# A change to a kernel

A Trainium2 kernel in raw Bass. Each change is traced through the code before it is run; then its result is given, and at the end why.

## The inputs

From the reference program:

~~~python
kernel_name = 'mk_audio_tower_d2_tok_audfeat512_r4_128af0'
~~~

The reference program's inputs, by name, type and shape:

~~~text
x: float32 [64, 125, 128]
L0_tok_Wl: float32 [124, 128]
L0_tok_bl: float32 [124]
L0_tok_bias: float32 [128]
L0_tok_Wc: float32 [512, 128, 31]
L0_tok_bc: float32 [512]
L0_tok_W2: float32 [128, 512]
L0_tok_b2: float32 [128]
L0_attn_wq: complex64 [8, 16, 16]
L0_attn_wk: complex64 [8, 16, 16]
L0_attn_wv: complex64 [8, 16, 16]
L0_attn_w1: complex64 [128, 128]
L0_attn_w2: complex64 [128, 128]
L0_attn_gn_scale: float32 [128]
L0_attn_gn_bias: float32 [128]
L0_ffn_Wg: float32 [128, 8]
L0_ffn_W1: float32 [8, 128, 512]
L0_ffn_b1: float32 [8, 512]
L0_ffn_W2: float32 [8, 512, 128]
L0_ffn_b2: float32 [8, 128]
L1_attn_Wq: float32 [128, 512]
L1_attn_Wkv: float32 [128, 1024]
L1_attn_Wo: float32 [512, 128]
L1_attn_mu: float32 [2, 8, 64]
L1_attn_gamma: float32 [128]
L1_attn_beta: float32 [128]
L1_ffn_gate_w: float32 [128, 16]
L1_ffn_gate_b: float32 [16]
L1_ffn_shared_w1: float32 [128, 192]
L1_ffn_shared_b1: float32 [192]
L1_ffn_shared_w2: float32 [96, 128]
L1_ffn_shared_b2: float32 [128]
L1_ffn_shared_act: float32 [5]
L1_ffn_expert_w1: float32 [16, 128, 192]
L1_ffn_expert_b1: float32 [16, 192]
L1_ffn_expert_w2: float32 [16, 96, 128]
L1_ffn_expert_b2: float32 [16, 128]
L1_ffn_expert_act: float32 [16, 5]
~~~

## The kernel

This version passes the check below. Parts that the changes do not touch are left out, as marked.

~~~python
import math
from contextlib import ExitStack
import numpy as np
import concourse.bass as bass
from concourse import mybir
F32 = mybir.dt.float32
F32R = mybir.dt.float32r
ALU = mybir.AluOpType
ACT = mybir.ActivationFunctionType
AX = mybir.AxisListType
NB, T, C = 64, 125, 128
KT, HK = 31, 4
HALF = (KT - 1) // 2
HID = 512
NO = HID // 128
S = T - KT + 1
SP = S + 1
GB = 4
NG = NB // GB
N = GB * SP
# ... lines 21 to 26 left out
E1, FI = 16, 96
# ... lines 28 to 41 left out
        def sb(name, shape, dt=F32):
            return ctx.enter_context(nc.sbuf_tensor("a_" + name, shape, dt))
        def pb(name):
            return ctx.enter_context(nc.psum_tensor("a_" + name, [128, 512], F32))
        def sem(name):
            signals.append(ctx.enter_context(nc.semaphore("a_" + name)))
            return signals[-1]
# ... lines 49 to 65 left out
        w2 = sb("w2", [128, NO, 128])
# ... lines 67 to 492 left out
class Layernorm:
    def __init__(self, nc, ctx, signals, name, ident, eps, p_t, p_x, rows=SP, tiles=GB):
        def sb(n, shape):
            return ctx.enter_context(nc.sbuf_tensor(f"{name}_{n}", shape, F32))
        def sem(n):
            signals.append(ctx.enter_context(nc.semaphore(f"{name}_{n}")))
            return signals[-1]
        self.nc, self.ident, self.eps, self.p_t, self.p_x, self.rows, self.tiles = nc, ident, eps, p_t, p_x, rows, tiles
        self.hg = sb("hg", [128, tiles * rows])
        self.stats = sb("stats", [rows, tiles, 6])
        self.mv = sb("mv", [rows, tiles, 2])
        self.var = sb("var", [rows, tiles])
        self.rstd = sb("rstd", [rows, tiles])
        self.power = sb("power", [rows, tiles])
        self.xn = sb("xn", [rows, tiles, 128])
        self.xT = sb("xT", [128, tiles * rows])
        self.s_hg, self.s_t1, self.s_stats, self.s_mv = sem("hg"), sem("to_rows"), sem("stats"), sem("mean_var")
        self.s_held = sem("dve_waits")
        self.s_var, self.s_rstd, self.s_xn, self.s_t2, self.s_xT = (
            sem("var_eps"), sem("rstd"), sem("xn"), sem("to_columns"), sem("xT"))
    def copy_in(self, dve, g, src, view=lambda ap: ap):
        dve.wait_ge(self.s_t1, g)
        self.nc.vector.tensor_copy(view(self.hg[:, :]), src).then_inc(self.s_hg, 1)
# ... lines 516 to 522 left out
    def statistics(self, dve, g, rows=None):
# ... lines 524 to 536 left out
    def inverse_root(self, pool, g):
        pool.wait_ge(self.s_var, g + 1)
        self.nc.gpsimd.tensor_tensor(self.rstd[:, :], self.var[:, :], self.power[:, :], ALU.pow).then_inc(self.s_rstd, 1)
    def normalise(self, dve, g):
        v = self.nc.vector
        dve.wait_ge(self.s_rstd, g + 1)
        dve.wait_ge(self.s_t2, g)
        for n in range(self.tiles):
            last = v.tensor_scalar(self.xn[:, n, :], self.p_t[0:self.rows, n * 128:(n + 1) * 128], self.mv[:, n, 0:1],
                                   self.rstd[:, n:n + 1], ALU.subtract, ALU.mult)
        last.then_inc(self.s_xn, 1)
# ... lines 548 to 553 left out
    def copy_out(self, act, g, to=None):
        act.wait_ge(self.s_t2, g + 1)
        self.nc.scalar.copy((self.xT if to is None else to)[:, :], self.p_x[:, 0:self.tiles * self.rows]).then_inc(self.s_xT, 1)
def phase_retention(nc, w, hT, ident):
    signals = []
    with ExitStack() as ctx:
        def sb(name, shape, dt=F32):
            return ctx.enter_context(nc.sbuf_tensor("b_" + name, shape, dt))
        def pb(name):
            return ctx.enter_context(nc.psum_tensor("b_" + name, [128, 512], F32))
        def sem(name):
            signals.append(ctx.enter_context(nc.semaphore("b_" + name)))
            return signals[-1]
# ... lines 567 to 573 left out
        w2 = sb("w2", [128, 128])
        gn = sb("gn", [128, 2])
        power = sb("power", [SP, GB * RH])
        xT = [sb(f"xT{i}", [128, N]) for i in range(2)]
        tq = [sb(f"tq{i}", [128, GB, 4, SP]) for i in range(2)]
        val = [sb(f"val{i}", [SP, GB, 2, NJ, 2, 2 * RD]) for i in range(2)]
        gate = [sb(f"gate{i}", [128, N]) for i in range(2)]
# ... lines 581 to 592 left out
        p_t, p_y = pb("p_t"), pb("p_y")
        p_p = [pb("p_p0"), pb("p_p1")]
        p_s = [pb(f"p_s{j}") for j in range(NJ)]
        ln = Layernorm(nc, ctx, signals, "b_ln", ident, LN_EPS, p_t, p_t)
        s_const, s_neg, s_fold, s_sw, s_zero = sem("const"), sem("negated"), sem("folded"), sem("score_w"), sem("zero")
# ... lines 598 to 604 left out
        NQ = 4
# ... lines 606 to 608 left out
        def groups(eng, body):
            body(0, 0)
            body(1, 1)
            with eng.Fori(1, NG // 2 - 1) as pair:
                body(2 * pair, 0)
                body(2 * pair + 1, 1)
            for g in range(NG - 2, NG + 2):
                body(g, g % 2)
# ... lines 617 to 625 left out
        def _(pe):
# ... lines 627 to 646 left out
            def combine(g, s, n):
                pe.wait_ge(s_sm, (g * GB + n + 1) * NJ)
                if n == 0 and exists(g - 1):
                    pe.wait_ge(s_yT, g)
                for i in range(4):
                    for j in range(NJ):
                        last = nc.tensor.matmul(p_y[32 * j:32 * j + 32, n * SP:(n + 1) * SP],
                                                val[s][:, n, i % 2, j, i // 2, :], sm[n % 2][:, j, i * SP:(i + 1) * SP],
                                                start=(i == 0), stop=(i == 3), skip_group_check=True)
                last.then_inc(s_y, 1)
# ... lines 657 to 698 left out
            def body(g, s):
                here, after = exists(g), exists(g + 1)
# ... lines 701 to 754 left out
            def body(g, s):
                if exists(g - 1):
                    act.wait_ge(s_y, g * GB)
                    if exists(g - 2):
                        act.wait_ge(s_ytok, g - 1)
                    nc.scalar.copy(y_T[:, :], p_y[:, 0:N]).then_inc(s_yT, 1)
                    act.wait_ge(s_yc, g)
                    nc.scalar.activation(ysq[:, :, :], yc[:, :, :], ACT.Square).then_inc(s_ysq, 1)
                if exists(g + 1):
                    copy_x(g + 1, 1 - s)
                if exists(g):
                    act.wait_ge(s_gate, g + 1)
                    if exists(g - 2):
                        act.wait_ge(s_prod, g - 1)
                    nc.scalar.activation(gate[s][:, :], p_p[0][:, 0:N], ACT.Silu).then_inc(s_gatec, 1)
                if exists(g + 1):
                    copy_projections(g + 1, 1 - s)
# ... lines 772 to 780 left out
            def body(g, s):
                if exists(g + 1):
                    ln.inverse_root(pool, g + 1)
                if exists(g - 1):
                    pool.wait_ge(s_yve, g)
                    nc.gpsimd.tensor_tensor(yrs[:, :], yve[:, :], power[:, :], ALU.pow).then_inc(s_yrs, 1)
            groups(pool, body)
        @block.vector
        def _(dve):
# ... lines 790 to 846 left out
            def body(g, s):
                here, after = exists(g), exists(g + 1)
# ... lines 849 to 874 left out
def phase_first_mixture(nc, w, hT, ident):
    N, ROWS, NG = WIDE, 128, NB * SP // WIDE
    signals = []
    with ExitStack() as ctx:
        def sb(name, shape, dt=F32):
            return ctx.enter_context(nc.sbuf_tensor("c_" + name, shape, dt))
        def pb(name):
            return ctx.enter_context(nc.psum_tensor("c_" + name, [128, 512], F32))
        def sem(name):
            signals.append(ctx.enter_context(nc.semaphore("c_" + name)))
            return signals[-1]
        NQ = E0 * NF
        SLOTS, LAG = 4, 6
# ... lines 888 to 891 left out
        w2 = sb("w2", [128, NQ, 128])
        b1 = sb("b1", [128, NQ])
# ... lines 894 to 898 left out
        x_hi = [sb(f"x_hi{i}", [128, N], F32R) for i in range(2)]
# ... lines 900 to 908 left out
        both = [sb(f"both{i}", [128, N]) for i in range(SLOTS)]
        p_h = [pb(f"p_h{i}") for i in range(SLOTS)]
        p_o = [pb(f"p_o{i}") for i in range(2)]
        p_t, p_b = pb("p_t"), pb("p_b")
        ln = Layernorm(nc, ctx, signals, "c_ln", ident, LN_EPS, p_t, p_t, rows=ROWS)
        s_const, s_w1in, s_w2in, s_w1hi, s_split = sem("const"), sem("w1_in"), sem("w2_in"), sem("w1_hi"), sem("w1_split")
        s_xhi, s_xlo, s_route, s_top, s_gap, s_odds, s_total, s_first, s_share = (
            sem("x_hi"), sem("x_lo"), sem("gate_logits"), sem("top"), sem("gap"), sem("odds"), sem("total"),
            sem("first_share"), sem("share"))
        s_bc, s_bcc = sem("share_rows"), sem("shares")
        s_up, s_sc, s_ge, s_bo, s_down = sem("up"), sem("scaled"), sem("gelu"), sem("both"), sem("down")
        s_h, s_set, s_b2, s_b2b = sem("h"), sem("set"), sem("b2_sum"), sem("b2_both")
        h_flat = hT[:, :, :].rearrange("p n s -> p (n s)")
        block = ctx.enter_context(nc.Block())
        def groups(eng, body):
            body(0, 0, False, True)
            with eng.Fori(0, NG // 2 - 1) as pair:
                body(2 * pair + 1, 1, True, True)
                body(2 * pair + 2, 0, True, True)
            body(NG - 1, 1, True, False)
# ... lines 929 to 936 left out
        def _(pe):
# ... lines 938 to 944 left out
            def spread(g):
# ... lines 946 to 954 left out
            def up(g, q, s):
# ... lines 956 to 960 left out
            def down(g, q, s):
                pe.wait_ge(s_bo, NQ * g + q + 1 + SLOTS)
                nc.tensor.matmul(p_o[s][:, 0:N], w2[:, q, :], both[q % SLOTS][:, :], start=(q == 0),
                                 stop=(q == NQ - 1)).then_inc(s_down, 1)
# ... lines 965 to 996 left out
        def _(act):
# ... lines 998 to 1005 left out
            def body(g, s, before, after):
                for q in range(NQ):
                    act.wait_ge(s_sc, NQ * g + q + 1 + SLOTS)
                    act.wait_ge(s_bo, NQ * g + q + 1)
                    nc.scalar.activation(hid[q % SLOTS][:, :, :], scaled[q % SLOTS][:, :, :], ACT.Gelu,
                                         bias=b1[:, q:q + 1]).then_inc(s_ge, 1)
                    if after:
                        if q == 12:
                            ln.copy_out(act, g + 1)
                        if q == 24:
                            copy_shares(g + 1, 1 - s)
# ... lines 1017 to 1020 left out
        def _(pool):
# ... lines 1022 to 1025 left out
            def exp_gap(g):
                pool.wait_ge(s_gap, g + 1)
                nc.gpsimd.tensor_tensor(odds[:, :], euler[:, :], gap[:, :], ALU.pow).then_inc(s_odds, 1)
            def body(g, s, before, after):
                for q in range(NQ):
                    pool.wait_ge(s_ge, NQ * g + q + 1 + SLOTS)
                    pool.wait_ge(s_down, NQ * g + q + 1)
                    nc.gpsimd.tensor_tensor(both[q % SLOTS][:, :], hid[q % SLOTS][:, 0, :], hid[q % SLOTS][:, 1, :],
                                            ALU.add).then_inc(s_bo, 1)
                    if after:
                        if q == 6:
                            ln.inverse_root(pool, g + 1)
                        if q == 17:
                            exp_gap(g + 1)
# ... lines 1040 to 1043 left out
        def _(dve):
# ... lines 1045 to 1070 left out
            def scale(g, q, s):
# ... lines 1072 to 1120 left out
def phase_attention(nc, w, hT, ident):
    signals = []
    with ExitStack() as ctx:
        def sb(name, shape, dt=F32):
            return ctx.enter_context(nc.sbuf_tensor("d_" + name, shape, dt))
        def pb(name, shape=(128, 512)):
            return ctx.enter_context(nc.psum_tensor("d_" + name, list(shape), F32))
        def sem(name):
            signals.append(ctx.enter_context(nc.semaphore("d_" + name)))
            return signals[-1]
# ... lines 1131 to 1133 left out
        NT = PB // 2
# ... lines 1135 to 1165 left out
        p_t, p_w, p_pt, p_v = pb("p_t"), pb("p_w"), pb("p_pt"), pb("p_v")
        ln1 = Layernorm(nc, ctx, signals, "d_ln1", ident, LN_EPS, p_t, p_t, rows=128, tiles=NT)
        ln2 = Layernorm(nc, ctx, signals, "d_ln2", ident, LN_EPS, p_w, p_w, rows=128, tiles=NT)
        s_const, s_set, s_proj, s_q, s_k, s_v = (
# ... lines 1170 to 1317 left out
        def _(act):
# ... lines 1319 to 1328 left out
            def key_squares(g, s, t):
# ... lines 1330 to 1333 left out
                for out in (k_sq[t][:, :, :, :, :], k_sq_hi[s][:, b, :, :, :]):
                    for k in range(KINDS):
                        last = nc.scalar.activation(out[:, :, :, k, :].rearrange("p b h j -> p (b h) j"),
                                                    kk[s][:, b, :, k, :].rearrange("p b h j -> p (b h) j"), ACT.Square,
                                                    scale=1.0 if k == 0 else 3.0 ** -0.5)
                last.then_inc(s_ksq, 1)
            def values_out(g, s):
                if exists(g - 2):
                    act.wait_ge(s_pv, NT * (g - 1))
                for t in range(NT):
                    act.wait_ge(s_proj, 10 * g + 9 + t)
                    nc.scalar.copy(val[s][:, t, :], p_p[t][:, :]).then_inc(s_v, 1)
# ... lines 1346 to 1350 left out
            def relu(g, t):
                act.wait_ge(s_s, NT * g + t + 1)
                ps = p_s[:, :, :].rearrange("p b (h k j) -> p (b h) k j", h=NHP, k=KINDS)
                nc.scalar.activation(r0[t][:, :, :, :].rearrange("p b h j -> p (b h) j"), ps[:, :, 0, :], ACT.Relu,
                                     scale=-1.0).then_inc(s_r0, 1)
            def exp(g, t):
                act.wait_ge(s_shift, NT * g + t + 1)
                nc.scalar.activation(dist[t][:, :, :, :], dist[t][:, :, :, :], ACT.Exp, scale=-SCALE).then_inc(s_exp, 1)
            def probs_out(g, t):
# ... lines 1360 to 1363 left out
                nc.scalar.copy(probT[:, :, :], p_pt[:, :].rearrange("p (h i) -> p h i", h=NHP)).then_inc(s_ptc, 1)
# ... lines 1365 to 1404 left out
            act.wait_ge(s_set, 4)
# ... lines 1406 to 1413 left out
        def _(pool):
            nc.gpsimd.memset(ln1.power[:, :], -0.5).then_inc(s_set, 1)
            nc.gpsimd.memset(ln2.power[:, :], -0.5).then_inc(s_set, 1)
            for q in q_bd:
                nc.gpsimd.memset(q[:, :, :, :], 0.0).then_inc(s_set, 1)
            pool.wait_ge(s_set, 4)
            ln1.inverse_root(pool, 0)
            ln1.inverse_root(pool, 1)
            def body(g, s):
                if exists(g + 2):
                    ln1.inverse_root(pool, g + 2)
                if exists(g - 1):
                    ln2.inverse_root(pool, g - 1)
            steps(pool, body)
        @block.vector
        def _(dve):
# ... lines 1430 to 1443 left out
            def distances(g, t):
# ... lines 1445 to 1447 left out
                v.scalar_tensor_tensor(flat(dist[t][:, :, :, :]), ps[:, :, 1, :], -1.0, flat(r0[t][:, :, :, :]),
                                       ALU.mult, ALU.min).then_inc(s_dist, 1)
            def shift(g, t):
# ... lines 1451 to 1456 left out
                v.scalar_tensor_tensor(flat(dist[t][:, :, :, :]), flat(dist[t][:, :, :, :]), 0.0, rowwise(d_low[t][:, :, :]),
                                       ALU.max, ALU.subtract).then_inc(s_shift, 1)
            def probabilities(g, t):
                i = NT * g + t
                dve.wait_ge(s_exp, i + 1)
                v.tensor_reduce(p_sum[t][:, :, :], dist[t][:, :, :, :], AX.X, ALU.add).then_inc(s_sum, 1)
                dve.wait_ge(s_sum, i + 1)
                v.reciprocal(p_inv[t][:, :, :], p_sum[t][:, :, :]).then_inc(s_inv, 1)
# ... lines 1465 to 1470 left out
            def residual(g, s):
# ... lines 1472 to 1475 left out
                v.tensor_tensor(ln2.hg[:, :], p_w[:, 0:M], x_res[s][:, :], ALU.add).then_inc(ln2.s_hg, 1)
            def low_k(g, s, t):
# ... lines 1478 to 1480 left out
                v.tensor_tensor(k_sq_lo[s][:, b, :, :, :].rearrange(flat_k), k_sq[t][:, :, :, :, :].rearrange(flat_k),
                                k_sq_hi[s][:, b, :, :, :].rearrange(flat_k).bitcast(F32), ALU.subtract).then_inc(s_lo, 1)
            def keep(g, s):
# ... lines 1484 to 1486 left out
                v.tensor_copy(x_res[s][:, :], ln1.xT[:, :]).then_inc(s_res, 1)
            def store_h(g):
                dve.wait_ge(ln2.s_t2, g + 1)
                v.tensor_scalar(y2[:, :], p_w[:, 0:M], gb[:, 0:1], gb[:, 1:2], ALU.mult, ALU.add).then_inc(s_y2, 1)
                dve.wait_ge(s_y2, g + 1)
                at = columns(g)
                v.tensor_tensor(at, by_position(y2[:, :]), at, ALU.add).then_inc(s_h, 1)
# ... lines 1494 to 1534 left out
            dve.wait_ge(s_const, CONST)
# ... lines 1536 to 1546 left out
def phase_second_mixture(nc, w, hT, ident, out):
    N, ROWS, NG = WIDE, 128, NB * SP // WIDE
    WN, WS = WIDE // 32, 32
    signals = []
    with ExitStack() as ctx:
        def sb(name, shape, dt=F32):
            return ctx.enter_context(nc.sbuf_tensor("e_" + name, shape, dt))
        def pb(name):
            return ctx.enter_context(nc.psum_tensor("e_" + name, [128, 512], F32))
        def sem(name):
            signals.append(ctx.enter_context(nc.semaphore("e_" + name)))
            return signals[-1]
        NE = E1 + 1
        NT = E1 * FI // 128 + 1
        rows_of = [128] * (NT - 1) + [FI]
        LAG = 4
# ... lines 1563 to 1568 stand in the diff
        w2 = sb("w2", [128, NT, 128])
        b1 = sb("b1", [128, 2, NT])
        b2 = sb("b2", [NE, 128])
# ... lines 1572 to 1585 stand in the diff
        logit = sb("logit", [ROWS, GB, E1])
        top = sb("top", [ROWS, GB, 8])
        want1 = sb("want1", [ROWS, GB, 8])
        want2 = sb("want2", [ROWS, GB, 8])
        less1 = sb("less1", [ROWS, GB, E1])
        less2 = sb("less2", [ROWS, GB, E1])
        hot1 = sb("hot1", [ROWS, GB, E1])
        hot2 = sb("hot2", [ROWS, GB, E1])
        part1 = sb("part1", [ROWS, GB, E1])
        part2 = sb("part2", [ROWS, GB, E1])
        cw = sb("cw", [ROWS, GB, E1])
        gap = sb("gap", [ROWS, GB])
        odds = sb("odds", [ROWS, GB])
# ... lines 1599 to 1609 stand in the diff
        o_col = sb("o_col", [128, N])
        o_tok = [sb(f"o_tok{i}", [ROWS, GB, C]) for i in range(2)]
        p_g, p_u, p_c = [[pb(f"p_{k}{i}") for i in range(2)] for k in "guc"]
        p_o, p_t = pb("p_o"), pb("p_t")
        ln = Layernorm(nc, ctx, signals, "e_ln", ident, LN_EPS, p_t, p_t, rows=ROWS)
# ... lines 1615 to 1629 stand in the diff
        def tokens(g):
            r, nb = g // (NB // WN), g % (NB // WN)
# ... lines 1632 to 1658 stand in the diff
                    sp.dma_start(dst.rearrange("n s c -> s n c"), o_tok[s][b * WS:b * WS + count, :, :])\
                        .then_inc(s_out[s], 16)
            for g in range(NG):
                store(g, g % 2)
            for s in range(2):
                sp.wait_ge(s_out[s], 16 * PARTS * (NG // 2))
# ... lines 1665 to 1672 stand in the diff
                    last = nc.tensor.matmul(p_t[0:ROWS, n * E1:(n + 1) * E1], ln.xT[:, n * ROWS:(n + 1) * ROWS], wg[:, :],
                                            start=True, stop=True, skip_group_check=True)
                last.then_inc(s_route, 1)
            def turn_weights(g):
                pe.wait_ge(s_cw, g + 1)
                for n in range(GB):
                    last = nc.tensor.transpose(p_t[0:E1, n * ROWS:(n + 1) * ROWS], cw[:, n, :], ident[0:ROWS, 0:ROWS])
                last.then_inc(s_cwt, 1)
            def turn_out(g):
                pe.wait_ge(s_ocol, g + 1)
                for n in range(GB):
                    last = nc.tensor.transpose(p_t[0:ROWS, n * 128:(n + 1) * 128], o_col[:, n * ROWS:(n + 1) * ROWS],
# ... lines 1685 to 1711 stand in the diff
                for e in range(NT):
# ... lines 1713 to 1727 stand in the diff
                        if e == 7:
                            route(g + 1)
                        if e == 10:
                            pe.wait_ge(s_logit, g + 2)
# ... lines 1732 to 1814 stand in the diff
            nc.gpsimd.memset(euler[:, :], math.e).then_inc(s_set, 1)
# ... lines 1816 to 1850 stand in the diff
            def held(eng=dve):
                eng.sem_inc(ln.s_held, 1)
            def choose(g):
                dve.wait_ge(s_route, g + 1)
                v.tensor_tensor(logit[:, :, :], p_t[0:ROWS, 0:GB * E1].rearrange("s (n e) -> s n e", n=GB),
                                gate_b[:, :].unsqueeze(1).to_broadcast([ROWS, GB, E1]), ALU.add).then_inc(s_logit, 1)
# ... lines 1857 to 1862 left out
                v.tensor_tensor(gap[:, :], top[:, :, 1], top[:, :, 0], ALU.subtract).then_inc(s_gap, 1)
# ... lines 1864 to 1874 left out
            def weigh(g):
                wide = [ROWS, GB, E1]
                dve.wait_ge(s_odds, g + 1)
                v.tensor_scalar(total[:, :], odds[:, :], 1.0, None, ALU.add).then_inc(s_total, 1)
                dve.wait_ge(s_total, g + 1)
                v.reciprocal(share[:, 0, :], total[:, :]).then_inc(s_first, 1)
                dve.wait_ge(s_first, g + 1)
                v.tensor_tensor(share[:, 1, :], share[:, 0, :], odds[:, :], ALU.mult).then_inc(s_share, 1)
                dve.wait_ge(s_share, g + 1)
                dve.wait_ge(s_hot, g + 1)
                v.tensor_tensor(part1[:, :, :], hot1[:, :, :], share[:, 0, :].unsqueeze(2).to_broadcast(wide), ALU.mult)
                v.tensor_tensor(part2[:, :, :], hot2[:, :, :], share[:, 1, :].unsqueeze(2).to_broadcast(wide), ALU.mult)\
                    .then_inc(s_parts, 1)
# ... lines 1888 to 1943 stand in the diff
            for i, part in enumerate((slice(0, NT // 2), slice(NT // 2, NT))):
                v.tensor_copy(w1_hi[:, part, :, :], w1[:, part, :, :]).then_inc(s_w1hi, 1)
# ... lines 1946 to 1981 stand in the diff
    d = {}
    X = f(x["x"])
    d["xT"] = f(X.transpose(2, 0, 1))
# ... lines 1985 to 1989 left out
    turns = 2.0 * np.pi * np.arange(T)[:, None] * np.arange(1, NFQ + 1)[None, :] / T
    waves = np.ones((T, NF2))
    waves[:, 1::2], waves[:, 2::2] = np.cos(turns), np.sin(turns)
    d["dft_t"] = f(waves.astype(np.float32))
# ... lines 1994 to 1997 left out
    back = waves[0:SP].T * (2.0 / T)
# ... lines 1999 to 2033 left out
    d["q_rows"] = f(np.broadcast_to(np.repeat([-0.5, -1.5], 64).astype(np.float32), (128, 128)))
    stacked = {n: np.concatenate([x["L1_ffn_expert_" + n], np.asarray(x["L1_ffn_shared_" + n])[None]])
               for n in ("w1", "b1", "w2", "b2", "act")}
    d["eWg"], d["egb"] = f(x["L1_ffn_gate_w"]), f(x["L1_ffn_gate_b"])
    tiles = E1 * FI // 128 + 1
    def hidden_rows(a):
        flat = a.reshape(-1, *a.shape[2:])
        flat = np.concatenate([flat, np.zeros((tiles * 128 - len(flat), *flat.shape[1:]), a.dtype)])
        return flat.reshape(tiles, 128, *flat.shape[1:]).swapaxes(0, 1)
    units = stacked["w1"].reshape(E1 + 1, C, FI, 2).transpose(0, 2, 3, 1)
    d["eW1"] = f(hidden_rows(units).transpose(3, 1, 2, 0))
    d["eb1"] = f(hidden_rows(stacked["b1"].reshape(E1 + 1, FI, 2)).transpose(0, 2, 1))
# ... lines 2046 to 2054 stand in the diff
    with nc.sbuf_tensor("hT", [C, NB, SP], F32) as hT, nc.sbuf_tensor("identity", [128, 128], F32) as ident:
        phase_token_mixer(nc, w, hT, ident)
        phase_retention(nc, w, hT, ident)
        phase_first_mixture(nc, w, hT, ident)
# ... lines 2059 to 2071 left out
~~~

## The check

Each version is built for the chip and then run in the instruction-level simulator with its race detector on. The run must end, and the outputs must be finite and agree with the reference within bounds. A version can fail by a data race, a semaphore race, a deadlock, NaN or inf, wrong values, a read of memory that it has not written, or a refusal by the build. The simulator fills memory that was never written with NaN and refuses most reads of bytes that still belong to an earlier tile. The race detector takes semaphore waits and drains, with what follows from them, as order. Queue order serves between TensorE's matmuls and transposes, except in the row-tile case below; on another engine it does not order a compute instruction's write after an earlier compute instruction's read, whatever the distance. It also counts as data races, when nothing orders them, two engines on one PSUM bank and 32-partition quadrant, reads included; two matmuls from different row tiles of one tiling mode into one bank and quadrant; and two Pool instructions in which different Q7 cores both read or both write the same 16 partitions, the cores being counted from each operand's start partition. A wait on an engine's compute instruction covers its earlier compute instructions. Most reads of SBUF or PSUM bytes last written under another tensor's name are refused, padding included.

## Change 1, to the kernel above

~~~diff
--- before.py
+++ after.py
@@ -1563,6 +1563,8 @@
         RING = 4
         FAR = 3.0e38
         PARTS = ROWS // WS
+        CR, LO = 48, 32
+        SMALLEST = 2.0 ** -40
         w1 = sb("w1", [128, NT, 2, 128])
         w1_hi = sb("w1_hi", [128, NT, 2, 128], F32R)
         w1_lo = sb("w1_lo", [128, NT, 2, 128], F32R)
@@ -1572,14 +1574,24 @@
         wg = sb("wg", [128, E1])
         gate_b = sb("gate_b", [ROWS, E1])
         par = sb("par", [128, 5, NT])
+        exp_par = sb("exp_par", [E1, 2])
         scale_e = sb("scale_e", [E1, 1])
+        tiny_e = sb("tiny_e", [E1, 1])
+        inv_e = sb("inv_e", [E1, 1])
+        inv_shared = sb("inv_shared", [128, 1])
+        tiny = sb("tiny", [128, NT])
+        slope = sb("slope", [128, NT])
+        slope_b = sb("slope_b", [128, NT])
+        shared_scale = sb("shared_scale", [128, 1])
+        lift = sb("lift", [128, NT])
+        mean_rstd = sb("mean_rstd", [ROWS, GB])
         raw_abs = sb("raw_abs", [128, 2, NT])
         raw_exp = sb("raw_exp", [128, 2, NT])
         raw_pos = sb("raw_pos", [128, 2, NT])
         clamp = sb("clamp", [128, 2, NT])
         clamp_neg = sb("clamp_neg", [128, 2, NT])
-        sel = sb("sel", [E1, NT - 1, 128])
-        sel_r = sb("sel_r", [E1, NT - 1, 128], F32R)
+        sel = sb("sel", [CR, NT - 1, 128])
+        sel_r = sb("sel_r", [CR, NT - 1, 128], F32R)
         euler = sb("euler", [ROWS, GB])
         x_hi = [sb(f"x_hi{i}", [128, N], F32R) for i in range(2)]
         x_lo = [sb(f"x_lo{i}", [128, N], F32R) for i in range(2)]
@@ -1599,11 +1611,9 @@
         total = sb("total", [ROWS, GB])
         share = sb("share", [ROWS, 2, GB])
         cwT = sb("cwT", [NE, N])
-        c_hi = [sb(f"c_hi{i}", [E1, N], F32R) for i in range(2)]
-        c_lo = [sb(f"c_lo{i}", [E1, N], F32R) for i in range(2)]
+        c_both = [sb(f"c_both{i}", [CR, N], F32R) for i in range(2)]
         gate = [sb(f"gate{i}", [128, N]) for i in range(RING)]
         up = [sb(f"up{i}", [128, N]) for i in range(RING)]
-        sig = [sb(f"sig{i}", [128, N]) for i in range(RING)]
         swish = [sb(f"swish{i}", [128, N]) for i in range(RING)]
         upw = [sb(f"upw{i}", [128, N]) for i in range(RING)]
         act_t = [sb(f"act_t{i}", [128, N]) for i in range(RING)]
@@ -1615,15 +1625,15 @@
         s_const, s_w1in, s_w1hi, s_split, s_set, s_sel = (
             sem("const"), sem("w1_in"), sem("w1_hi"), sem("w1_split"), sem("set"), sem("sel"))
         s_par, s_clamp, s_clipup = sem("par"), sem("clamp"), sem("clipped_up")
+        s_nmr, s_ready, s_slope = sem("mean_rstd"), sem("scales"), sem("slope")
         s_xhi, s_xlo, s_route, s_logit, s_top, s_want, s_gap, s_less, s_hot, s_odds = (
             sem("x_hi"), sem("x_lo"), sem("gate_logits"), sem("logit"), sem("top"), sem("want"), sem("gap"), sem("less"),
             sem("hot"), sem("odds"))
         s_total, s_first, s_share, s_parts, s_cw, s_cwt, s_cwT, s_chi, s_clo = (
             sem("total"), sem("first_share"), sem("share"), sem("parts"), sem("cw"), sem("cwT_made"), sem("cwT"),
             sem("c_hi"), sem("c_lo"))
-        s_mm, s_lin, s_clip, s_sig, s_sw, s_upw, s_act, s_down = (
-            sem("up_products"), sem("biased"), sem("clipped"), sem("sigmoid"), sem("swish"), sem("weighted_up"),
-            sem("activated"), sem("down"))
+        s_mm, s_clip, s_sw, s_upw, s_act, s_down = (
+            sem("up_products"), sem("clipped_gate"), sem("swish"), sem("weighted_up"), sem("activated"), sem("down"))
         s_ocol, s_ot, s_otok = sem("out_columns"), sem("out_rows"), sem("out_tokens")
         s_out = [sem("stored0"), sem("stored1")]
         block = ctx.enter_context(nc.Block())
@@ -1632,27 +1642,20 @@
             return hT[:, nb * WN:(nb + 1) * WN, r * WS:(r + 1) * WS]
         def as_tokens(ap):
             return ap.rearrange("p (n s) -> p n s", n=WN)
-        def groups(eng, body):
-            for g in range(NG):
-                body(g, g % 2, g > 0, g < NG - 1)
-        def slot(s, e):
-            return (s * NT + e) % 2
-        def ring(s, e):
-            return (s * NT + e) % RING
-        def back(s, e):
-            return 2 if s == 0 and e < 2 else RING
+        def step(g, e):
+            return NT * g + e
         @block.sync
         def _(sp):
             for dst, src in ((wg[:, :], w["eWg"]), (b1[:, :, :], w["eb1"]), (b2[:, :], w["eb2"]),
                              (gate_b[:, :], w["egb"].partition_broadcast(ROWS)), (w2[:, :, :], w["eW2"]),
                              (par[:, :, :], w["epar"]), (sel[:, :, :], w["sel"])):
                 sp.dma_start(dst, src).then_inc(s_const, 16)
-            sp.dma_start(scale_e[:, :], w["escale"]).then_inc(s_const, 16)
+            sp.dma_start(exp_par[:, :], w["escale"]).then_inc(s_const, 16)
             sp.dma_start(w1[:, :, :, :], w["eW1"]).then_inc(s_w1in, 16)
             def store(g, s):
                 r, nb = g // (NB // WN), g % (NB // WN)
                 count = min(WS, S - r * WS)
-                sp.wait_ge(s_otok, g + 2)
+                sp.wait_ge(s_otok, g + 1)
                 for b in range(PARTS):
                     first = nb * WN + b
                     dst = out[first:first + PARTS * (GB - 1) + 1:PARTS, r * WS:r * WS + count, :]
@@ -1665,8 +1668,6 @@
         CONST = 16 * 8
         @block.tensor
         def _(pe):
-            pe.sem_inc(s_down, RING)
-            pe.sem_inc(s_ot, 1)
             def route(g):
                 pe.wait_ge(ln.s_xT, g + 1)
                 for n in range(GB):
@@ -1685,27 +1686,29 @@
                                                ident[:, :])
                 last.then_inc(s_ot, 1)
             def ups(g, s, e):
-                k, rows = slot(s, e), rows_of[e]
-                pe.wait_ge(s_lin, NT * g + e + 1)
-                for j, bank in enumerate((p_g[k], p_u[k])):
+                k, rows = step(g, e), rows_of[e]
+                if k >= 2:
+                    pe.wait_ge(s_clipup, k - 1)
+                for j, bank in enumerate((p_g[k % 2], p_u[k % 2])):
                     o = bank[0:rows, 0:N]
                     nc.tensor.matmul(o, w1_hi[:, e, j, 0:rows], x_hi[s][:, :], start=True, stop=False)
                     nc.tensor.matmul(o, w1_hi[:, e, j, 0:rows], x_lo[s][:, :], start=False, stop=False)
                     last = nc.tensor.matmul(o, w1_lo[:, e, j, 0:rows], x_hi[s][:, :], start=False, stop=True)
                 if e < NT - 1:
-                    pe.wait_ge(s_upw, NT * g + e + 1)
-                    o = p_c[k][:, 0:N]
-                    nc.tensor.matmul(o, sel_r[:, e, :], c_hi[s][:, :], start=True, stop=False)
-                    last = nc.tensor.matmul(o, sel_r[:, e, :], c_lo[s][:, :], start=False, stop=True)
+                    if k >= 2:
+                        pe.wait_ge(s_upw, k - 1)
+                    last = nc.tensor.matmul(p_c[k % 2][:, 0:N], sel_r[:, e, :], c_both[s][:, :], start=True, stop=True)
                 last.then_inc(s_mm, 1)
-            def down(g, s, e):
+            def down(g, e):
+                k = step(g, e)
                 if e == 0:
-                    pe.wait_ge(s_ocol, g)
+                    if g > 0:
+                        pe.wait_ge(s_ocol, g)
                     pe.wait_ge(s_cwT, g + 1)
                     nc.tensor.matmul(p_o[:, 0:N], b2[:, :], cwT[:, :], start=True, stop=False)
-                pe.wait_ge(s_act, NT * g + e + 1 + RING)
-                nc.tensor.matmul(p_o[:, 0:N], w2[0:rows_of[e], e, :], act_t[ring(s, e)][0:rows_of[e], :], start=False, stop=e == NT - 1)\
-                    .then_inc(s_down, 1)
+                pe.wait_ge(s_act, k + 1)
+                nc.tensor.matmul(p_o[:, 0:N], w2[0:rows_of[e], e, :], act_t[k % RING][0:rows_of[e], :], start=False,
+                                 stop=e == NT - 1).then_inc(s_down, 1)
             def body(g, s, before, after):
                 pe.wait_ge(s_xlo, g + 1)
                 pe.wait_ge(s_clo, g + 1)
@@ -1713,15 +1716,15 @@
                     ups(g, s, e)
                     if e < LAG:
                         if before:
-                            down(g - 1, 1 - s, NT - LAG + e)
+                            down(g - 1, NT - LAG + e)
                     elif e > LAG:
                         if e == LAG + 1:
-                            down(g, s, 0)
-                        down(g, s, e - LAG)
+                            down(g, 0)
+                        down(g, e - LAG)
                     if after:
                         if e == 1:
                             if before:
-                                pe.wait_ge(s_otok, g)
+                                pe.wait_ge(s_otok, g - 1)
                             ln.to_rows(pe, g + 1)
                         if e == 5:
                             ln.to_columns(pe, g + 1)
@@ -1732,83 +1735,88 @@
                             turn_weights(g + 1)
                     if e == NT - 1 and before:
                         if after:
-                            pe.wait_ge(s_cwT, g + 2)
+                            pe.wait_ge(s_chi, g + 2)
+                            pe.wait_ge(s_clo, g + 2)
                         turn_out(g - 1)
             ln.to_rows(pe, 0)
             ln.to_columns(pe, 0)
             pe.wait_ge(s_const, CONST)
             route(0)
             turn_weights(0)
-            pe.wait_ge(s_cwT, 1)
             pe.wait_ge(s_split, 2)
             pe.wait_ge(s_sel, 1)
-            groups(pe, body)
+            for g in range(NG):
+                body(g, g % 2, g > 0, g < NG - 1)
             for e in range(NT - LAG, NT):
-                down(NG - 1, 1, e)
+                down(NG - 1, e)
             turn_out(NG - 1)
         @block.scalar
         def _(act):
-            act.sem_inc(s_lin, 2)
-            act.sem_inc(s_otok, 1)
             def turn_copy(g):
                 act.wait_ge(s_cwt, g + 1)
-                if not (isinstance(g, int) and g == 0):
-                    act.wait_ge(s_down, NT * (g - 1) + 1 + RING)
-                act.wait_ge(s_clo, g)
+                if g >= 1:
+                    act.wait_ge(s_down, step(g - 1, 0) + 1)
                 nc.scalar.copy(cwT[0:E1, :], p_t[0:E1, 0:N]).then_inc(s_cwT, 1)
-            def rows_out(g, s):
-                act.wait_ge(s_ot, g + 2)
+                act.wait_ge(s_ready, 2)
                 if g >= 2:
-                    act.wait_ge(s_out[s], 16 * PARTS * (g // 2))
-                nc.scalar.copy(o_tok[s][:, :, :], p_t[0:ROWS, :].rearrange("s (n c) -> s n c", n=GB)).then_inc(s_otok, 1)
-            def high_x(g, s):
+                    act.wait_ge(s_mm, step(g - 1, 0))
+                nc.scalar.activation(c_both[g % 2][0:E1, :], p_t[0:E1, 0:N], ACT.Copy, scale=scale_e[:, :]).then_inc(s_chi, 1)
+            def rows_out(g):
+                act.wait_ge(s_ot, g + 1)
+                if g >= 2:
+                    act.wait_ge(s_out[g % 2], 16 * PARTS * (g // 2))
+                nc.scalar.copy(o_tok[g % 2][:, :, :], p_t[0:ROWS, :].rearrange("s (n c) -> s n c", n=GB)).then_inc(s_otok, 1)
+            def high_x(g):
                 act.wait_ge(ln.s_xT, g + 1)
-                if not (isinstance(g, int) and g < 2):
-                    act.wait_ge(s_mm, NT * (g - 1))
-                nc.scalar.copy(x_hi[s][:, :], ln.xT[:, :]).then_inc(s_xhi, 1)
+                if g >= 2:
+                    act.wait_ge(s_mm, step(g - 1, 0))
+                nc.scalar.copy(x_hi[g % 2][:, :], ln.xT[:, :]).then_inc(s_xhi, 1)
             def copy_in(g):
                 act.wait_ge(ln.s_t1, g)
                 nc.scalar.copy(as_tokens(ln.hg[:, :]), tokens(g)).then_inc(ln.s_hg, 1)
-            def linear(g, s, e):
-                k, r, rows = slot(s, e), ring(s, e), rows_of[e]
-                act.wait_ge(s_mm, NT * g + e + 1)
-                act.wait_ge(s_act, NT * g + e + 1 + RING - back(s, e))
-                nc.scalar.activation(gate[r][0:rows, :], p_g[k][0:rows, 0:N], ACT.Identity, bias=b1[0:rows, 0, e:e + 1])
-                nc.scalar.activation(up[r][0:rows, :], p_u[k][0:rows, 0:N], ACT.Identity, bias=b1[0:rows, 1, e:e + 1])\
-                    .then_inc(s_lin, 1)
-            def sigmoid(g, s, e):
-                k, rows = ring(s, e), rows_of[e]
-                act.wait_ge(s_clip, NT * g + e + 1)
-                nc.scalar.activation(sig[k][0:rows, :], gate[k][0:rows, :], ACT.Sigmoid, scale=par[0:rows, 0, e:e + 1]).then_inc(s_sig, 1)
-            def body(g, s, before, after):
-                for e in range(NT):
-                    linear(g, s, e)
-                    if e > 0:
-                        sigmoid(g, s, e - 1)
-                    elif before:
-                        sigmoid(g - 1, 1 - s, NT - 1)
-                    if e == 0 and after:
-                        copy_in(g + 1)
-                    if e == 5 and after:
-                        ln.copy_out(act, g + 1)
-                        high_x(g + 1, 1 - s)
-                    if e == NT - 1 and before:
-                        rows_out(g - 1, 1 - s)
-                    if e == 10 and after:
-                        turn_copy(g + 1)
+            def normalise(g):
+                act.wait_ge(s_nmr, g + 1)
+                act.wait_ge(ln.s_t2, g)
+                for n in range(GB):
+                    last = nc.scalar.activation(ln.xn[:, n, :], p_t[0:ROWS, n * 128:(n + 1) * 128], ACT.Identity,
+                                                bias=mean_rstd[:, n:n + 1], scale=ln.rstd[:, n:n + 1])
+                last.then_inc(ln.s_xn, 1)
+            def silu(g, e):
+                k, rows = step(g, e), rows_of[e]
+                act.wait_ge(s_clip, k + 1)
+                if k >= RING:
+                    act.wait_ge(s_act, k + 1 - RING)
+                nc.scalar.activation(swish[k % RING][0:rows, :], gate[k % RING][0:rows, :], ACT.Silu,
+                                     bias=slope_b[0:rows, e:e + 1], scale=slope[0:rows, e:e + 1]).then_inc(s_sw, 1)
+            normalise(0)
             ln.copy_out(act, 0)
-            high_x(0, 0)
+            high_x(0)
             act.wait_ge(s_const, CONST)
             nc.scalar.activation(raw_abs[:, :, :], par[:, 3:5, :], ACT.Abs).then_inc(s_par, 1)
             act.wait_ge(s_par, 1)
             nc.scalar.activation(raw_exp[:, :, :], raw_abs[:, :, :], ACT.Exp, scale=-1.0).then_inc(s_par, 1)
             act.wait_ge(s_par, 2)
             nc.scalar.activation(raw_abs[:, :, :], raw_exp[:, :, :], ACT.Ln, bias=1.0).then_inc(s_par, 1)
-            act.wait_ge(s_set, 5)
+            act.wait_ge(s_set, 7)
             turn_copy(0)
-            groups(act, body)
-            sigmoid(NG - 1, 1, NT - 1)
-            rows_out(NG - 1, 1)
+            act.wait_ge(s_clamp, 4)
+            for g in range(NG):
+                before, after = g > 0, g < NG - 1
+                for e in range(NT):
+                    silu(g, e)
+                    if after:
+                        if e == 0:
+                            copy_in(g + 1)
+                        if e == 3:
+                            normalise(g + 1)
+                        if e == 5:
+                            ln.copy_out(act, g + 1)
+                            high_x(g + 1)
+                        if e == 10:
+                            turn_copy(g + 1)
+                    if e == NT - 1 and before:
+                        rows_out(g - 1)
+            rows_out(NG - 1)
         @block.gpsimd
         def _(pool):
             nc.gpsimd.memset(ln.power[:, :], -0.5).then_inc(s_set, 1)
@@ -1816,35 +1824,33 @@
             nc.gpsimd.memset(want1[:, :, :], FAR).then_inc(s_set, 1)
             nc.gpsimd.memset(want2[:, :, :], FAR).then_inc(s_set, 1)
             nc.gpsimd.memset(cwT[:, :], 1.0).then_inc(s_set, 1)
-            pool.wait_ge(s_set, 5)
-            def swish_of(g, s, e):
-                r, rows = ring(s, e), rows_of[e]
-                pool.wait_ge(s_sig, NT * g + e + 1)
-                pool.wait_ge(s_act, NT * g + e + 1 + RING - back(s, e))
-                nc.gpsimd.tensor_tensor(swish[r][0:rows, :], gate[r][0:rows, :], sig[r][0:rows, :], ALU.mult).then_inc(s_sw, 1)
+            for c in c_both:
+                nc.gpsimd.memset(c[:, :].bitcast(F32), 0.0).then_inc(s_set, 1)
+            pool.wait_ge(s_set, 7)
+            def combine(g, e):
+                k, rows = step(g, e), rows_of[e]
+                pool.wait_ge(s_sw, k + 1)
+                pool.wait_ge(s_upw, k + 1)
+                if k >= RING:
+                    pool.wait_ge(s_down, k + 1 - RING)
+                nc.gpsimd.tensor_tensor(act_t[k % RING][0:rows, :], upw[k % RING][0:rows, :], swish[k % RING][0:rows, :],
+                                        ALU.mult).then_inc(s_act, 1)
             def exp_gap(g):
                 pool.wait_ge(s_gap, g + 1)
                 nc.gpsimd.tensor_tensor(odds[:, :], euler[:, :], gap[:, :], ALU.pow).then_inc(s_odds, 1)
-            def body(g, s, before, after):
+            ln.inverse_root(pool, 0)
+            exp_gap(0)
+            for g in range(NG):
                 for e in range(NT):
-                    if e > 0:
-                        swish_of(g, s, e - 1)
-                    elif before:
-                        swish_of(g - 1, 1 - s, NT - 1)
-                    if after:
+                    combine(g, e)
+                    if g < NG - 1:
                         if e == 1:
                             ln.inverse_root(pool, g + 1)
                         if e == 7:
                             exp_gap(g + 1)
-            ln.inverse_root(pool, 0)
-            exp_gap(0)
-            groups(pool, body)
-            swish_of(NG - 1, 1, NT - 1)
         @block.vector
         def _(dve):
             v = nc.vector
-            dve.sem_inc(s_upw, 2)
-            dve.sem_inc(s_act, RING)
             def low_x(g, s):
                 dve.wait_ge(s_xhi, g + 1)
                 v.tensor_tensor(x_lo[s][:, :], ln.xT[:, :], x_hi[s][:, :].bitcast(F32), ALU.subtract).then_inc(s_xlo, 1)
@@ -1888,56 +1894,73 @@
                 dve.wait_ge(s_parts, g + 1)
                 dve.wait_ge(s_cwt, g)
                 v.tensor_tensor(cw[:, :, :], part1[:, :, :], part2[:, :, :], ALU.add).then_inc(s_cw, 1)
-            def split_weights(g, s):
-                dve.wait_ge(s_cwT, g + 1)
-                v.tensor_scalar(c_hi[s][:, :], cwT[0:E1, :], scale_e[:, :], None, ALU.mult).then_inc(s_chi, 1)
+            def split_weights(g):
                 dve.wait_ge(s_chi, g + 1)
-                v.scalar_tensor_tensor(c_lo[s][:, :], cwT[0:E1, :], scale_e[:, :], c_hi[s][:, :].bitcast(F32), ALU.mult,
+                c = c_both[g % 2]
+                v.scalar_tensor_tensor(c[LO:LO + E1, :], p_t[0:E1, 0:N], scale_e[:, :], c[0:E1, :].bitcast(F32), ALU.mult,
                                        ALU.subtract).then_inc(s_clo, 1)
-            def clip(g, s, e):
-                r, rows = ring(s, e), rows_of[e]
-                dve.wait_ge(s_lin, NT * g + e + 3)
-                v.tensor_scalar(gate[r][0:rows, :], gate[r][0:rows, :], clamp[0:rows, 0, e:e + 1],
+            def clip(g, e):
+                k, rows = step(g, e), rows_of[e]
+                dve.wait_ge(s_mm, k + 1)
+                if k >= RING:
+                    dve.wait_ge(s_sw, k + 1 - RING)
+                v.tensor_scalar(gate[k % RING][0:rows, :], p_g[k % 2][0:rows, 0:N], clamp[0:rows, 0, e:e + 1],
                                 clamp_neg[0:rows, 0, e:e + 1], ALU.min, ALU.max).then_inc(s_clip, 1)
-                v.tensor_scalar(up[r][0:rows, :], up[r][0:rows, :], clamp_neg[0:rows, 1, e:e + 1], None, ALU.max)\
-                    .then_inc(s_clipup, 1)
-            def weigh_up(g, s, e):
-                k, r, rows = slot(s, e), ring(s, e), rows_of[e]
-                dve.wait_ge(s_clipup, NT * g + e + 1)
+                v.tensor_scalar(up[k % RING][0:rows, :], p_u[k % 2][0:rows, 0:N], clamp[0:rows, 1, e:e + 1],
+                                clamp_neg[0:rows, 1, e:e + 1], ALU.min, ALU.max).then_inc(s_clipup, 1)
+            def weigh_up(g, e):
+                k, rows = step(g, e), rows_of[e]
+                dve.wait_ge(s_clipup, k + 1)
+                if k >= RING:
+                    dve.wait_ge(s_act, k + 1 - RING)
                 if e < NT - 1:
-                    v.scalar_tensor_tensor(upw[r][0:rows, :], up[r][0:rows, :], clamp[0:rows, 1, e:e + 1],
-                                           p_c[k][0:rows, 0:N], ALU.min, ALU.mult).then_inc(s_upw, 1)
+                    v.scalar_tensor_tensor(upw[k % RING][0:rows, :], up[k % RING][0:rows, :], lift[0:rows, e:e + 1],
+                                           p_c[k % 2][0:rows, 0:N], ALU.add, ALU.mult).then_inc(s_upw, 1)
                 else:
-                    v.tensor_scalar(upw[r][0:rows, :], up[r][0:rows, :], clamp[0:rows, 1, e:e + 1], par[0:rows, 1, e:e + 1],
-                                    ALU.min, ALU.mult).then_inc(s_upw, 1)
-            def combine(g, s, e):
-                r, rows = ring(s, e), rows_of[e]
-                dve.wait_ge(s_sw, NT * g + e + 1)
-                dve.wait_ge(s_upw, NT * g + e + 3)
-                dve.wait_ge(s_down, NT * g + e + 1 + RING - back(s, e))
-                v.tensor_tensor(act_t[r][0:rows, :], upw[r][0:rows, :], swish[r][0:rows, :], ALU.mult).then_inc(s_act, 1)
+                    v.tensor_scalar(upw[k % RING][0:rows, :], up[k % RING][0:rows, :], lift[0:rows, e:e + 1],
+                                    shared_scale[0:rows, :], ALU.add, ALU.mult).then_inc(s_upw, 1)
+            def negative_mean(g):
+                dve.wait_ge(ln.s_rstd, g + 1)
+                v.scalar_tensor_tensor(mean_rstd[:, :], ln.mv[:, :, 0], -1.0, ln.rstd[:, :], ALU.mult, ALU.mult)\
+                    .then_inc(s_nmr, 1)
             def finish(g):
-                dve.wait_ge(s_down, NT * (g + 1) + RING)
-                dve.wait_ge(s_ot, g + 1)
+                dve.wait_ge(s_down, NT * (g + 1))
+                if g >= 1:
+                    dve.wait_ge(s_ot, g)
                 v.tensor_tensor(as_tokens(o_col[:, :]), as_tokens(p_o[:, 0:N]), tokens(g), ALU.add).then_inc(s_ocol, 1)
             ln.copy_in(dve, 0, tokens(0), as_tokens)
             ln.statistics(dve, 0)
-            ln.normalise(dve, 0)
+            negative_mean(0)
             low_x(0, 0)
             dve.wait_ge(s_const, CONST)
             dve.wait_ge(s_set, 5)
             choose(0)
-            v.tensor_scalar(raw_pos[:, :, :], par[:, 3:5, :], 0.0, None, ALU.max).then_inc(s_clamp, 1)
+            v.tensor_scalar(raw_pos[:, :, :], par[:, 3:5, :], 0.0, None, ALU.max)
+            v.scalar_tensor_tensor(tiny[:, :], par[:, 0, :], -1.0, par[:, 0, :], ALU.mult, ALU.max)
+            v.scalar_tensor_tensor(tiny_e[:, :], exp_par[:, 0:1], -1.0, exp_par[:, 0:1], ALU.mult, ALU.max)\
+                .then_inc(s_clamp, 1)
             v.tensor_copy(sel_r[:, :, :], sel[:, :, :]).then_inc(s_sel, 1)
             dve.wait_ge(s_clamp, 1)
+            v.tensor_scalar(tiny[:, :], tiny[:, :], SMALLEST, SMALLEST, ALU.is_lt, ALU.mult)
+            v.tensor_scalar(tiny_e[:, :], tiny_e[:, :], SMALLEST, SMALLEST, ALU.is_lt, ALU.mult).then_inc(s_ready, 1)
+            dve.wait_ge(s_ready, 1)
+            v.tensor_tensor(slope[:, :], par[:, 0, :], tiny[:, :], ALU.add)
+            v.tensor_tensor(tiny_e[:, :], exp_par[:, 0:1], tiny_e[:, :], ALU.add).then_inc(s_slope, 1)
+            dve.wait_ge(s_slope, 1)
+            v.reciprocal(inv_e[:, :], tiny_e[:, :])
+            v.reciprocal(inv_shared[:, :], slope[:, NT - 1:NT]).then_inc(s_slope, 1)
+            dve.wait_ge(s_slope, 2)
+            v.tensor_tensor(scale_e[:, :], exp_par[:, 1:2], inv_e[:, :], ALU.mult).then_inc(s_ready, 1)
+            v.tensor_tensor(shared_scale[:, :], par[:, 1, NT - 1:NT], inv_shared[:, :], ALU.mult)
+            v.tensor_tensor(slope_b[:, :], slope[:, :], b1[:, 0, :], ALU.mult)
+            v.tensor_tensor(lift[:, :], b1[:, 1, :], par[:, 2, :], ALU.add)
             dve.wait_ge(s_par, 3)
             v.tensor_tensor(clamp[:, :, :], raw_pos[:, :, :], raw_abs[:, :, :], ALU.add).then_inc(s_clamp, 1)
             dve.wait_ge(s_clamp, 2)
-            v.tensor_scalar(clamp_neg[:, :, :], clamp[:, :, :], -1.0, None, ALU.mult)
-            v.tensor_tensor(b1[:, 1, :], b1[:, 1, :], par[:, 2, :], ALU.add).then_inc(s_clamp, 1)
+            v.scalar_tensor_tensor(clamp_neg[:, :, :], clamp[:, :, :], -1.0, b1[:, :, :], ALU.mult, ALU.subtract)\
+                .then_inc(s_clamp, 1)
             dve.wait_ge(s_clamp, 3)
-            v.tensor_tensor(clamp[:, 1, :], clamp[:, 1, :], par[:, 2, :], ALU.add)
-            v.tensor_tensor(clamp_neg[:, 1, :], clamp_neg[:, 1, :], par[:, 2, :], ALU.add).then_inc(s_clamp, 1)
+            v.tensor_tensor(clamp[:, :, :], clamp[:, :, :], b1[:, :, :], ALU.subtract).then_inc(s_clamp, 1)
             weigh(0)
             dve.wait_ge(s_w1in, 16)
             dve.wait_ge(s_clamp, 4)
@@ -1946,36 +1969,27 @@
                 dve.wait_ge(s_w1hi, i + 1)
                 v.tensor_tensor(w1_lo[:, part, :, :], w1[:, part, :, :], w1_hi[:, part, :, :].bitcast(F32), ALU.subtract)\
                     .then_inc(s_split, 1)
-            split_weights(0, 0)
-            def body(g, s, before, after):
+            split_weights(0)
+            for g in range(NG):
+                before, after = g > 0, g < NG - 1
                 for e in range(NT):
-                    early = back(s, e) < RING
-                    if early and before:
-                        combine(g - 1, 1 - s, NT - 2 + e)
-                    clip(g, s, e)
-                    weigh_up(g, s, e)
-                    if e > 1:
-                        combine(g, s, e - 2)
-                    elif before and not early:
-                        combine(g - 1, 1 - s, NT - 2 + e)
-                    if e == 3 and before:
+                    clip(g, e)
+                    weigh_up(g, e)
+                    if e == 5 and before:
                         finish(g - 1)
                     if after:
                         if e == 1:
                             ln.statistics(dve, g + 1)
-                        if e == 3:
-                            ln.normalise(dve, g + 1)
+                        if e == 2:
+                            negative_mean(g + 1)
                         if e == 6:
-                            low_x(g + 1, 1 - s)
+                            low_x(g + 1, 1 - g % 2)
                         if e == 7:
                             choose(g + 1)
                         if e == 8:
                             weigh(g + 1)
                         if e == 11:
-                            split_weights(g + 1, 1 - s)
-            groups(dve, body)
-            combine(NG - 1, 1, NT - 2)
-            combine(NG - 1, 1, NT - 1)
+                            split_weights(g + 1)
             finish(NG - 1)
 def layouts(x):
     f = lambda a: np.ascontiguousarray(np.asarray(a))
@@ -2046,9 +2060,10 @@
     d["eW2"] = f(hidden_rows(stacked["w2"]))
     d["eb2"] = f(stacked["b2"])
     d["epar"] = f(hidden_rows(np.broadcast_to(stacked["act"][:, None, :], (E1 + 1, FI, 5))).transpose(0, 2, 1))
-    d["escale"] = f(stacked["act"][:E1, 1:2])
+    d["escale"] = f(stacked["act"][:E1, 0:2])
     owner = np.arange(E1 * FI).reshape(tiles - 1, 128) // FI
-    d["sel"] = (owner[None] == np.arange(E1)[:, None, None]).astype(np.float32)
+    spread = (owner[None] == np.arange(E1)[:, None, None]).astype(np.float32)
+    d["sel"] = f(np.concatenate([spread, np.zeros_like(spread), spread]))
     d["mask"] = f(np.tile(np.where((pos >= 0) & (pos < T), 0.0, MASKED).astype(np.float32), (1, HK)))
     return d
 def build(nc, w, out):
~~~

### Trace

1. Hunks in order.
 - Buffers: `CR`, `LO` and small parameter tiles are added; `sel` grows to 48 rows; `c_hi/c_lo` become `c_both`; `sig` goes.
 - Semaphores: `s_nmr`, `s_ready`, `s_slope` are added; `s_lin`, `s_sig` and all initial `sem_inc` calls go; counts become `step(g,e)`.
 - SP: loads `exp_par`; `store` waits `g + 1`.
 - PE: `ups` waits `s_clipup`/`s_upw`, with one K=48 selection matmul; `down` and the `s_otok` wait are re-indexed, and the `turn_out` guard waits `s_chi` and `s_clo` in place of `s_cwT`.
 - ACT: `linear` and `sigmoid` go; `silu` and `normalise` arrive; `turn_copy` also writes `c_both`.
 - Pool: two memsets, and `combine` in place of the swish product.
 - DVE: `clip` reads PSUM, `split_weights` reads `p_t`, the constant setup is new, and `combine` goes.
 - Host: `escale` has two columns and `sel` 48 rows.

2. Sizes. NT = 1536/128+1 = 13 and RING = 4. With ROWS = 128 and GB = 4, N = 512 and NG = 64*96/512 = 12. PSUM still has p_g, p_u, p_c (six banks), p_o and p_t, eight in all. SBUF loses four `sig` tiles of 2 KiB and two of the four coefficient tiles, while the additions are tiny. Space shrinks.

3. Are rows 16 to 31 of `c_both` defined? Pool memsets all 48 rows, making `s_set` 5+2 = 7. ACT waits `s_set, 7` before `turn_copy(0)`, and DVE writes rows 32:48 after `s_chi`. `sel` has spread, zeros, spread at 0, 16, 32, so the K=48 product gives hi+lo. The DVE op has one PSUM input, SBUF inputs in quadrant 0 and output start 32. Its operands are legal.

4. Setup mathematics. The gate is clipped at ±c−b1, then Silu(slope·gate+slope·b1) equals slope times the old swish; `scale_e = par1/slope` restores it. Up is clipped at ±c−b1, then `lift = b1+par2` is added. `clamp_neg = -clamp-b1` is signalled before `clamp` is overwritten. `tiny`, `tiny_e`, `slope` and `inv_e` have waits `s_clamp 1`, `s_ready 1`, `s_slope 1`, `s_slope 2` between dependent instructions. ACT reads `scale_e` after `s_ready, 2` and `slope_b` after `s_clamp, 4`, which covers earlier DVE writes. Nothing here gives a wrong value.

5. Rings, for step k. `ups(k)` waits `s_clipup, k-1`, so clip k−2 has left the banks, and `s_upw, k-1` frees p_c. `clip(k)` overwrites gate after `s_sw, k-3`. Does `up` have its same-engine order against weigh_up(k−4)? `s_mm, k+1` implies PE had seen `s_upw` of at least k−2, even at e = 12 through the preceding step. At k = 4 that is 2, above the needed 1. `swish` and `upw` wait `s_act, k-3`, and `act_t` waits `s_down, k-3`. All slots are ordered.

6. Deadlock, middle group g = 5. copy_in at ACT e=0, to_rows at PE e=1, statistics at DVE e=1, inverse_root at Pool e=1, negative_mean at DVE e=2 and normalise at ACT e=3 go forward. PE's down(5,0) after ups(5,5) waits `s_ocol, 5` from finish(4), which follows weigh_up(5,5). That needs combine(5,1) only, whose `s_down` is step(5,0)−2, supplied by down(4,·) in e<4. Turn_copy at ACT e=10, split at DVE e=11 and PE's `s_clo` wait at e=12 also advance. No cycle appears.

7. Normaliser reuse. ACT's normalise(g) reads `mean_rstd` and `rstd`. Their next writes depend on statistics(g+1), hence on to_rows and on ACT's copy_in(g+1), which follows normalise(g) in the strict FIFO and whose completion covers it. `xn` has `s_t2, g`. Closed.

8. Bank p_t inside the loop. ACT's `turn_copy` ends with `s_chi`, and DVE's `split_weights` waits on it. PE's turn_out waits `s_chi` and `s_clo` at g+2. For g=11 the body's opening `s_clo, 12` serves. to_rows(g+1) in body g waits `s_otok, g-1`: for g=2 that is 1, rows_out(0), exactly the last p_t reader. In body 1 the opening `s_clo, 2` covers it.

9. Body 11 has no to_rows. Is rows_out(9) before turn_out(10)? ups(11,12), k=155, waits `s_clipup, 154`. Clip(11,10) waited for a `s_sw` count belonging to silu(11,6), queued on ACT after rows_out(9). Ordered.

10. Last use: is rows_out(10)'s read of p_t before turn_out(11)'s write? In the ACT loop, at g=11, e=12, `silu(g, e)` comes first and `rows_out(g - 1)` last. So silu(11,12) raises `s_sw` to 156 and only then is rows_out(10) issued, waiting `s_ot, 11`.
 PE meanwhile issues turn_out(10) (`s_ot` = 11), down(11,9..12), then turn_out(11). Its printed body has one wait, `pe.wait_ge(s_ocol, g + 1)`, here 12.
 That comes from finish(11), which waits `s_down, 156` and `s_ot, 11`. `s_down` 156 needs `s_act` 156, and combine(11,12) needs `s_sw` 156 and `s_upw` 156. Neither covers rows_out(10), which sits after silu(11,12). `s_ot` 11 shows only that turn_out(10) wrote the bank, not that ACT read it.

11. Does another wait carry `s_otok` 11 to PE? `s_otok` is waited on by `store` on SP and by the to_rows guard, absent for g=11. The final `down` calls wait only `s_act`. Previously `rows_out(g-1)` ran before the final `sigmoid(NG - 1, 1, NT - 1)`, so `s_sig` carried the order through swish, combine and down. That sigmoid is removed and no replacement follows rows_out(10). The ACT read of `p_t[0:ROWS, :]` and the PE transposes into the same bank and quadrants are unordered. The Trainium skill's PSUM page says the chip does not arbitrate two engines on one bank and quadrant, and asks for a semaphore guard.

12. Remaining: `o_col` is rewritten by finish(g) after `s_ot, g`, so turn_out(g−1) has read it. `o_tok` waits `s_out[g%2]` at 64·(g//2), with PARTS = 4. `store` waits `s_otok, g+1`, matching the removed initial increment. Both hold.

13. Weighing: setup, rings and progress hold on paper. The missing edge between rows_out(10) and turn_out(11) exists on every schedule, whichever finishes first, and a detector using semaphore order should report it at the tail. The remaining doubt is an unseen builder rule for the new activation forms. The forecast is a data race on p_t.

Verdict before the run: it fails with a data race (chance of passing: 6 in 100).

### Result

The version failed with a data race.

~~~text
PsumBankConflict: PSUM bank conflict (core 0): PE WRITE(e_p_t) and the earlier Activation READ(e_p_t) both use PSUM bank 7, partitions 0-31, and nothing orders them: the earlier instruction is Activation instruction #2081 and engine PE is only synchronized with Activation instructions through #2080.
Prior Instruction I-14625 : ACT TensorCopy wait:S[e_stored0]>=320 out=[dt.float32@e_o_tok0_set:[[512, 128], [1, 512]]] in=[dt.float32@e_p_t_set:[[512, 128], [1, 512]]]  update:S[e_out_tokens]++1
Current Instruction I-13896 :  PE Matmult wait:S[e_out_columns]>=12 out=[dt.float32@e_p_t_set:[[512, 128], [1, 128]]] in=[dt.float32@identity_set:[[128, 128], [1, 128]], dt.float32@e_o_col_set:[[512, 128], [1, 128]]] start_tensor_calc=True stop_tensor_calc=True is_transpose=True tile_size=(128, 128) tile_position=(0, 0) 
~~~

## Trying a fix

Steps 10 and 11 found this fault. The read #2081 is `rows_out(10)`, matching its `e_stored0` wait of 320; the write is `turn_out(11)`, waiting `e_out_columns` 12. PE is synchronized only through #2080, `silu(11,12)`. PE must wait for `s_otok` 11, `NG - 1`.

~~~diff
--- before.py
+++ after.py
@@ -1750,4 +1750,5 @@
             for e in range(NT - LAG, NT):
                 down(NG - 1, e)
+            pe.wait_ge(s_otok, NG - 1)
             turn_out(NG - 1)
         @block.scalar
~~~

`s_otok` reaches 11 on completion of `rows_out(10)`, so its bank read precedes the last transposes. That copy needs `s_ot` 11, already raised by `turn_out(10)`, and the store of group 8, so no cycle arises. The twelfth increment follows `turn_out(11)` and hence this wait. No space is added. Earlier `turn_out` calls are ordered by later ACT work. The remaining risk is a fault in the last store or wrong values that the early stop hid. Chance of passing: 92 in 100.

The patched version passed the check.

The pass confirms that `s_otok` 11 supplies the missing edge from `rows_out(10)` to `turn_out(11)`, and the check found no further fault behind the stop; the patched version was not run on a chip. The patch cures the fault. It gives up only the overlap of that copy with the last transposes, which was the fault itself, and keeps the whole change. The code shows no other place to mend: earlier `turn_out` calls are already ordered.

## Why change 1 failed

Two engines on one PSUM bank and quadrant need a wait that covers the earlier access itself, not the instruction queued before it.

Before the change, `sigmoid(NG - 1, 1, NT - 1)` followed the last loop's `rows_out` on ACT, and its `s_sig` carried the order through swish, combine and down. That call went.

The PSUM page says the chip does not arbitrate such a pair. An overlap raises `PSUM_COLLISION`, and transposes landing early would replace group 10's rows. The distance through Pool, PE and DVE may usually hide this (not run), but nothing guarantees it, least of all if the store wait delays the copy.

The trace in hindsight. The forecast was right, by the real cause. Steps 10 and 11 decided it, and the message and the passing patch bear them out.

The recount agrees: step 9's k = 11·13+12 = 155, its wait of 154 and `s_sw` 150, which is `silu(11,6)`; step 6's `combine(5,1)` at 66 needing `s_down` 63.

Step 7 leans on left-out lines of `to_rows` and `statistics`, and N = 512 in step 2 on a left-out `WIDE`. Step 13's doubt about a builder rule is settled by the patched version, which keeps the new activation forms and passes.

To carry over. When a change removes the last instruction that an engine issues after a PSUM read, follow the waits of the final writer of that bank in the tail, and check that one covers the read itself rather than the instruction just before it.
